# A change to a kernel

A Trainium2 kernel in Tile for eight cores. Each change is traced through the code before it is run; then its result is given, and at the end why.

## The inputs

From the reference program:

~~~python
kernel_name = 'mk_adaln_d1_jaxref_r4_f7cf9a'
~~~

The reference program's inputs, by name, type and shape, before any split over the cores:

~~~text
L0_attn_x: bfloat16 [4, 1024, 512]
L0_attn_ln1_g: bfloat16 [512]
L0_attn_ln1_b: bfloat16 [512]
L0_attn_ln2_g: bfloat16 [512]
L0_attn_ln2_b: bfloat16 [512]
L0_attn_tm_w: bfloat16 [512]
L0_attn_tm_u: bfloat16 [512]
L0_attn_tm_mu_r: bfloat16 [512]
L0_attn_tm_mu_k: bfloat16 [512]
L0_attn_tm_mu_v: bfloat16 [512]
L0_attn_tm_Wr: bfloat16 [512, 512]
L0_attn_tm_Wk: bfloat16 [512, 512]
L0_attn_tm_Wv: bfloat16 [512, 512]
L0_attn_tm_Wout: bfloat16 [512, 512]
L0_attn_cm_mu_r: bfloat16 [512]
L0_attn_cm_mu_k: bfloat16 [512]
L0_attn_cm_Wr: bfloat16 [512, 512]
L0_attn_cm_Wk: bfloat16 [512, 512]
L0_attn_cm_Wv: bfloat16 [512, 512]
L0_ffn_Wr: bfloat16 [8, 512]
L0_ffn_Wg: bfloat16 [8, 352, 512]
L0_ffn_Wu: bfloat16 [8, 352, 512]
L0_ffn_Wd: bfloat16 [8, 512, 352]
L0_ffn_Wsg: bfloat16 [704, 512]
L0_ffn_Wsu: bfloat16 [704, 512]
L0_ffn_Wsd: bfloat16 [512, 704]
L0_c: bfloat16 [4, 512]
L0_wmod: bfloat16 [512, 3072]
~~~

## The kernel

This version passes the check below. Parts that the changes do not touch are left out, as marked.

~~~python
import concourse.bass as bass
import concourse.tile as tile
from concourse import mybir
from concourse.libnrt import PhysicalAddress
from concourse.replica_groups import get_dma_mask_from_physical, logical_to_physical_core_id
BF = mybir.dt.bfloat16
F16 = mybir.dt.float16
F32 = mybir.dt.float32
I32 = mybir.dt.int32
U16 = mybir.dt.uint16
ALU = mybir.AluOpType
ACTF = mybir.ActivationFunctionType
AXX = mybir.AxisListType.X
ET = mybir.EngineType
AX = ("core_a", "core_b", "hbm")
AB = ("core_a", "core_b")
EPS = 1e-5
GROUPS = [list(range(8))]
R = 126
FT = [(0, 128), (128, 128), (256, 96)]
TW = ("tm_Wr", "tm_Wk", "tm_Wv", "tm_Wout", "cm_Wr", "cm_Wk", "cm_Wv")
def input_shard_spec():
    s = {"L0_attn_x": (AB, None, None), "L0_c": (AB, None)}
    for w in TW:
        s["L0_attn_" + w] = (AB, "hbm")
    for w in ("Wg", "Wu", "Wd"):
        s["L0_ffn_" + w] = (AX, None, None)
    s["L0_ffn_Wsg"] = ("hbm", AB)
    s["L0_ffn_Wsu"] = ("hbm", AB)
    s["L0_ffn_Wsd"] = (AB, "hbm")
    return s
def kernel(tc, ins, outs):
    nc = tc.nc
    out = outs[0]
# ... lines 35 to 41 stand in the diff
        pool = lambda n, b=1: es.enter_context(tc.sbuf_pool(name=n, bufs=b))
        cp, wp, ap_, kp = pool("const"), pool("wts"), pool("act"), pool("work", 2)
        ps = es.enter_context(tc.psum_pool(name="ps", bufs=3))
        pt_cm = tc.psum_pool(name="pt", bufs=1)
        pt = pt_cm.__enter__()
        ep_cm = tc.sbuf_pool(name="early", bufs=1)
        ep = ep_cm.__enter__()
# ... lines 49 to 68 stand in the diff
        for i, v in enumerate(vecA):
            SP.dma_start(out=vrowA[i:i + 1, :], in_=A(v)[:].unsqueeze(0))
        SP.dma_start(out=vrowA[6:8, :], in_=xin[0, bass.ds((pid % 2) * 510, 2), :])
        for i in range(3, 7):
            SP.dma_start(out=nat1[:, i, :], in_=A(TW[i])[:, :])
        vrowB = ep.tile([12, 512], BF, name="vrowB")
        for i, v in enumerate(vecB):
            SP.dma_start(out=vrowB[i:i + 1, :], in_=A(v)[:].unsqueeze(0))
        SP.dma_start(out=vrowB[4:12, :], in_=Fw("Wr")[:, :])
        ns = ap_.tile([128, 2052], BF, tag="xa", name="ns")
        natg = ns[:, 0:768].rearrange("p (i f n) -> p i f n", i=2, f=3)
        natsd = ns[:, 768:1120]
        for i, w in enumerate(("Wsg", "Wsu")):
            SP.dma_start(out=natg[:, i, 0:2, :], in_=Fw(w)[0:256, :].rearrange("(a p) n -> p a n", p=128))
            SP.dma_start(out=natg[0:96, i, 2, :], in_=Fw(w)[256:352, :])
        SP.dma_start(out=natsd, in_=Fw("Wsd")[:, :])
        natm = ep.tile([128, 2, 3, 512], BF, name="natm")
        natd = ap_.tile([128, 2052], BF, tag="h2T", name="natd")[:, 0:1408].rearrange("p (a n) -> p a n", a=4)
        for i, w in enumerate(("Wg", "Wu")):
            SP.dma_start(out=natm[:, i, 0:2, :], in_=Fw(w)[0, 0:256, :].rearrange("(a p) n -> p a n", p=128))
            SP.dma_start(out=natm[0:96, i, 2, :], in_=Fw(w)[0, 256:352, :])
        SP.dma_start(out=natd, in_=Fw("Wd")[0, :, :].rearrange("(a p) n -> p a n", p=128))
        ident = cp.tile([128, 128], BF, name="ident")
        G.memset(ident[:], 0.0)
        G.affine_select(out=ident[:], in_=ident[:], compare_op=ALU.not_equal, fill=1.0, base=0,
                        pattern=[[-1, 128]], channel_multiplier=1)
        mhalf = cp.tile([128, 8], F32, name="mhalf")
        G.memset(mhalf[:], -0.5)
        onesm = cp.tile([128, 128], F32, name="onesm")
        G.memset(onesm[:], 1.0 / 512)
        mtab = cp.tile([128, 8], F32, name="mtab")
        G.memset(mtab[:], 0.0)
        G.memset(mtab[:, 1:8:2], 1.0)
        maskc = cp.tile([128, 1], F32, name="maskc")
# ... lines 103 to 108 stand in the diff
                        pattern=[[1, 128]], channel_multiplier=-1)
        io = lambda t, pat, **kw: G.iota(t, pat, allow_small_or_imprecise_dtypes=True, **kw)
# ... lines 111 to 117 stand in the diff
        io(it64[:], [[1, 64]], base=0, channel_multiplier=0)
        val4 = cp.tile([128, 2], F32, name="val4")
        io(val4[:], [[512, 2]], base=0, channel_multiplier=4)
        pidx = cp.tile([128, 1], I32, name="pidx")
        io(pidx[:], [[0, 1]], base=0, channel_multiplier=1)
        plo = cp.tile([128, 2], I32, name="plo")
        V.tensor_scalar(plo[:, 0:1], pidx[:], 15, None, ALU.bitwise_and)
        V.tensor_scalar(plo[:, 1:2], pidx[:], 4, None, ALU.arith_shift_right)
        plof = cp.tile([128, 2], F32, name="plof")
        V.tensor_copy(plof[:], plo[:])
        Qm = cp.tile([128, 128], F16, name="Qm")
        V.tensor_scalar(Qm[:], it16[:].rearrange("p a b -> p (a b)"), plof[:, 0:1], None, ALU.is_equal)
        R8 = cp.tile([128, 8], F32, name="R8")
        V.tensor_scalar(R8[:], iota8[:], plof[:, 1:2], None, ALU.is_equal)
        src1 = ep.tile([128, 3, 256], BF, name="src1")
        src2 = ep.tile([128, 4, 256], BF, name="src2")
        src3 = ep.tile([128, 1088], BF, name="src3")
        src4 = ep.tile([128, 4352], BF, name="src4")
        dst1 = wp.tile([128, 8, 768], BF, name="dst1")
        dst2 = wp.tile([128, 8, 1024], BF, name="dst2")
        dst3 = wp.tile([128, 8, 1088], BF, name="dst3")
        dst4 = wp.tile([128, 8, 4352], BF, name="dst4")
# ... lines 140 to 145 left out
        def src_2():
            p = tp()
            for i in range(4):
                for j in range(2):
                    PE.transpose(p[:, (i * 2 + j) * 128:(i * 2 + j + 1) * 128], nat1[:, 3 + i, j * 128:(j + 1) * 128], ident[:])
            S.copy(src2[:].rearrange("p a b -> p (a b)"), p[:])
        def src_3():
            p = tp()
            for i in range(2):
                for f, (f0, fn) in enumerate(FT):
                    PE.transpose(p[:, i * 352 + f0:i * 352 + f0 + fn], natg[0:fn, i, f, :], ident[0:fn, 0:fn])
            S.copy(src3[:, 0:704], p[:, 0:704])
            p = tp()
            for f, (f0, fn) in enumerate(FT):
                PE.transpose(p[0:fn, f * 128:(f + 1) * 128], natsd[:, f0:f0 + fn], ident[:])
            S.copy(src3[:, 704:960], p[:, 0:256])
            S.copy(src3[0:96, 960:1088], p[0:96, 256:384])
        def src_4():
            for i in range(2):
                for k2_ in range(2):
                    p = tp()
                    for kk in range(2):
                        k = k2_ * 2 + kk
                        for f, (f0, fn) in enumerate(FT):
                            PE.transpose(p[:, kk * 352 + f0:kk * 352 + f0 + fn], natm[0:fn, i, f, k * 128:(k + 1) * 128], ident[0:fn, 0:fn])
                    S.copy(src4[:, i * 1408 + k2_ * 704:i * 1408 + (k2_ + 1) * 704], p[:, 0:704])
            for f, (f0, fn) in enumerate(FT):
                p = tp()
                for dt in range(4):
                    PE.transpose(p[0:fn, dt * 128:(dt + 1) * 128], natd[:, dt, f0:f0 + fn], ident[:])
# ... lines 176 to 181 stand in the diff
        vcB = cp.tile([128, 4, 4], F32, name="vcB")
        wrT = cp.tile([128, 4, 8], BF, name="wrT")
        pv = tp()
# ... lines 185 to 200 stand in the diff
                return vcA[:, k, i:i + 1]
# ... lines 202 to 218 stand in the diff
        def lhs2(w, ct, dt):
            o = w * 256 + (ct % 2) * 128
            return dst2[:, dt * 2 + ct // 2, o:o + 128]
        def row2(w, ct):
# ... lines 223 to 228 stand in the diff
        V.tensor_mul(sc[:], sg[:], ccol[:])
        scb = cp.tile([128, 4, 128], BF, name="scb")
        V.tensor_copy(scb[:], sc[:].unsqueeze(2).to_broadcast([128, 4, 128]))
        def mod_row(src):
            p = mm()
            for k in range(4):
                PE.matmul(p[:], scb[:, k, :], src[:, k, :], start=(k == 0), stop=(k == 3))
            return p
        def mod_cols(dst, src):
            p = mm()
            for j in range(4):
                for k in range(4):
                    PE.matmul(p[:, j:j + 1], src[:, k, j * 128:(j + 1) * 128], sc[:, k:k + 1], start=(k == 0), stop=(k == 3))
# ... lines 242 to 262 stand in the diff
            V.tensor_mul(e[:, :, n:2 * n], e[:, :, 0:n], e[:, :, 0:n])
            p = mm()
            for k in range(4):
                PE.matmul(p[:, 0:2 * n], onesm[:], e[:, k, 0:2 * n], start=(k == 0), stop=(k == 3))
            m = kp.tile([128, 4], F32, tag="hm_", name="hm_")
            V.tensor_copy(m[:, 0:2 * n], p[:, 0:2 * n])
            q = kp.tile([128, 2], F32, tag="hq", name="hq")
            V.tensor_mul(q[:, 0:n], m[:, 0:n], m[:, 0:n])
            V.tensor_sub(q[:, 0:n], m[:, n:2 * n], q[:, 0:n])
            G.tensor_scalar(q[:, 0:n], q[:, 0:n], EPS, None, ALU.add)
            G.tensor_tensor(q[:, 0:n], q[:, 0:n], mhalf[:, 0:n], ALU.pow)
            z = kp.tile([128, 4, 2], F32, tag="hz", name="hz")
            V.tensor_sub(z[:, :, 0:n], src, m[:, 0:n].unsqueeze(1).to_broadcast([128, 4, n]))
            V.tensor_mul(dst, z[:, :, 0:n], q[:, 0:n].unsqueeze(1).to_broadcast([128, 4, n]))
        def transposed(pz, z, u):
            for k in range(4):
                PE.transpose(pz[:, k * 256 + u * 128:k * 256 + (u + 1) * 128], z[:, k * 128:(k + 1) * 128], ident[:])
        h_sb = ap_.tile([128, 4, 512], BF, tag="h_sb", name="h_sb")
        hT = ap_.tile([128, 4, 514], BF, tag="hT", name="hT")
        xrk = big(0)[:].rearrange("p (a k n) -> p a k n", a=2, k=4)
        xvr = big(1)[:].rearrange("p (a k n) -> p a k n", a=2, k=4)
        xr, xk, xv, rw = xrk[:, 0], xrk[:, 1], xvr[:, 0], xvr[:, 1]
# ... lines 285 to 301 stand in the diff
        def halo1():
            zt = cp.tile([128, 4, 2], F32, name="zt")
            halo_norm(zt[:], vcA[:, :, 6:8], 2)
            V.tensor_mul(zt[:], zt[:], mcol[:, 4:8].unsqueeze(2).to_broadcast([128, 4, 2]))
            V.tensor_add(hraw[:], zt[:], mcol[:, 0:4].unsqueeze(2).to_broadcast([128, 4, 2]))
            halo_norm(zt[:], hraw[:], 2)
            V.tensor_mul(zt[:], zt[:], vcA[:, :, 0:1].to_broadcast([128, 4, 2]))
            V.tensor_add(zt[:], zt[:], vcA[:, :, 1:2].to_broadcast([128, 4, 2]))
            V.tensor_scalar(hT[:, :, 0:2], zt[:], maskc[:], None, ALU.mult)
        def mixes(dsts, srcT, mus, lo, n, soff):
            dl = kp.tile([128, 4, 258], BF, tag="dl", name="dl")
            for k in range(4):
                cur, prv = srcT[:, k, lo + soff:lo + soff + n], srcT[:, k, lo + soff - 1:lo + soff - 1 + n]
                V.tensor_sub(dl[:, k, 0:n], cur, prv)
                for d, mu in zip(dsts, mus):
                    V.scalar_tensor_tensor(d[:, k, lo:lo + n], dl[:, k, 0:n], vc(mu, k), prv, ALU.mult, ALU.add)
        def s1b(g):
            lo, n = (0, 257) if g == 0 else (257, 256)
            mixes((xr, xk, xv), hT, ("tm_mu_r", "tm_mu_k", "tm_mu_v"), lo, n, 1)
            for dt in range(4):
                pr, pk, pv_ = mm(), mm(), ma()
                for w, (p, src) in enumerate(((pr, xr), (pk, xk), (pv_, xv))):
# ... lines 324 to 326 left out
                S.activation(rs_[:, 0:n], pr[:, 0:n], ACTF.Sigmoid)
                ks_ = kp.tile([128, 257], BF, tag="sk", name="sk")
                S.activation(ks_[:, 0:n], pk[:, 0:n], ACTF.Sigmoid, bias=ub[:, dt:dt + 1])
                vs_ = kp.tile([128, 257], BF, tag="sv", name="sv")
                V.tensor_mul(vs_[:, 0:n], pv_[:, 0:n], ks_[:, 0:n])
                V.tensor_mul(rw[:, dt, lo:lo + n], vs_[:, 0:n], rs_[:, 0:n])
            if g == 0:
                p = mm()
                for dt in range(4):
                    for ct in range(4):
                        PE.matmul(p[:, dt:dt + 1], lhs2(0, ct, dt), rw[:, ct, 0:1], start=(ct == 0), stop=(ct == 3))
                xah = cp.tile([128, 4, 1], F32, name="xah")
                V.tensor_add(xah[:, :, 0], hraw[:, :, 1], p[:, 0:4])
                zh = cp.tile([128, 4, 1], F32, name="zh")
                halo_norm(zh[:], xah[:], 1)
                V.tensor_mul(zh[:], zh[:], vcB[:, :, 0:1])
                V.tensor_add(zh[:], zh[:], vcB[:, :, 1:2])
                V.tensor_scalar(h2T[:, :, 0:1], zh[:], maskc[:], None, ALU.mult)
            pz = tp()
            for u in range(2):
                tt = g * 2 + u
                p = ma()
# ... lines 349 to 369 stand in the diff
                t = lp.tile([128, 4, 512], BF, tag="wmx", name="wmx")
# ... lines 371 to 377 stand in the diff
                    mod_cols(mcol[:, 4 + 4 * i:8 + 4 * i], t)
            gbc = cp.tile([128, 4], BF, name="gbc")
            mod_cols(gbc[:], wms[3])
            clampg(mcol[:, 16:20], gbc[:], [128, 4])
            V.tensor_scalar(mcol[:, 12:16], mcol[:, 12:16], 1.0, None, ALU.add)
        k2 = ap_.tile([128, 4, 514], BF, tag="hT", name="k2")
        def s2(g):
            lo = g * 256
            mixes((xr, xk), h2T, ("cm_mu_r", "cm_mu_k"), lo, 256, 1)
            for dt in range(4):
                p = mm()
                for ct in range(4):
                    PE.matmul(p[:, 0:256], lhs2(2, ct, dt), xk[:, ct, lo:lo + 256], start=(ct == 0), stop=(ct == 3))
                rk = kp.tile([128, 256], BF, tag="rk", name="rk")
                S.activation(rk[:], p[:, 0:256], ACTF.Relu)
                V.tensor_mul(k2[:, dt, lo:lo + 256], rk[:], rk[:])
            pz = tp()
            for u in range(2):
                tt = g * 2 + u
                tk = slice(tt * 128, (tt + 1) * 128)
                p = ma()
                for ct in range(4):
                    PE.matmul(r4(p), xr[:, ct, tk], row2(1, ct), start=(ct == 0), stop=(ct == 3))
                r2 = kp.tile([128, 512], BF, tag="r2", name="r2")
                S.activation(r2[:], p[:], ACTF.Sigmoid)
# ... lines 403 to 418 stand in the diff
        def router(g):
            hm = hms[g]
            t_ = lambda shape, dt_, name: ap_.tile(shape, dt_, name=f"{name}{g}")
            p = mm()
            for u in range(2):
                for k in range(4):
                    PE.matmul(p[:, u * 8:u * 8 + 8], hm[:, u * 128:(u + 1) * 128, k], wrT[:, k, :], start=(k == 0), stop=(k == 3))
            lg = t_([128, 2, 8], F32, "lg")
# ... lines 427 to 434 left out
            M = t_([128, 2, 2, 8], BF, "M")
            for c in range(2):
                V.tensor_tensor(M[:, c], iota8[:].unsqueeze(1).to_broadcast([128, 2, 8]),
                                ixf[:, :, c:c + 1].to_broadcast([128, 2, 8]), ALU.is_equal)
            Ms = t_([128, 2, 8], BF, "Ms")
            V.tensor_add(Ms[:], M[:, 0], M[:, 1])
# ... lines 441 to 448 left out
            cnt = t_([128, 9], F32, "cnt")
            V.tensor_scalar(cnt[:, 0:8], posn[:, 16:24], 1.0, float(R), ALU.max, ALU.min)
            V.reduce_max(cnt[:, 8:9], posn[:, 16:24], axis=AXX)
            cnti = t_([128, 9], I32, "cnti")
            V.tensor_copy(cnti[:], cnt[:])
            ov = t_([128, 16], F32, "ov")
            V.tensor_scalar(ov[:], posn[:, 0:16], R - 0.5, 4096.0, ALU.is_ge, ALU.mult)
            V.tensor_add(ov[:], ov[:], posn[:, 0:16])
            pb = t_([128, 2, 8], F32, "pb")
            V.tensor_add(pb[:], ov[:].rearrange("p (u e) -> p u e", u=2), base128[:].unsqueeze(1).to_broadcast([128, 2, 8]))
            sm_ = t_([128, 2, 2, 8], F32, "smk")
            for c in range(2):
                V.tensor_mul(sm_[:, c], M[:, c], pb[:])
            sl = t_([128, 4], F32, "sl")
            V.reduce_sum(sl[:], sm_[:].rearrange("p c u e -> p (c u) e"), axis=AXX)
            si = t_([128, 3, 4], I32, "si")
            V.tensor_copy(si[:, 0], sl[:])
# ... lines 466 to 468 left out
            V.tensor_copy(sf[:], si[:, 1:3])
            p = mm()
            for c in range(2):
                for u in range(2):
                    j = c * 2 + u
                    a = kp.tile([128, 128], BF, tag="dA", name="dA", bufs=4)
                    V.tensor_scalar(a[:], it16[:].rearrange("p a b -> p (a b)"), sf[:, 0, j:j + 1], None, ALU.is_equal)
                    b = kp.tile([128, 64], BF, tag="dB", name="dB", bufs=4)
# ... lines 477 to 483 stand in the diff
            idx = t_([128, 96], U16, "idx")
            V.tensor_copy(idx[:], p[:, 0:96])
            d = t_([128, 2, 8], F32, "dd")
            V.tensor_sub(d[:], m8[:], m8[:, :, 0:1].to_broadcast([128, 2, 8]))
            e1 = t_([128, 2, 8], F32, "e1")
            e2 = t_([128, 2, 8], F32, "e2")
            S.activation(e1[:], d[:], ACTF.Sigmoid)
            S.activation(e2[:], d[:], ACTF.Sigmoid, scale=-1.0)
            V.reciprocal(e2[:], e2[:])
            V.tensor_mul(e1[:], e1[:], e2[:])
            sm2 = t_([128, 2], F32, "sm2")
            V.reduce_sum(sm2[:], e1[:], axis=AXX)
# ... lines 496 to 507 stand in the diff
                V.tensor_mul(wg[:], r["M"][:, 1], r["w"][:, :, 1:2].to_broadcast([128, 2, 8]))
                V.tensor_add(wf[:], wf[:], wg[:])
                acc = fp.tile([128, 2, 512], F32, tag="wmx", name="acc")
                V.memset(acc[:], 0.0)
                for e in range(8):
                    gu = fp.tile([128, 3, 256], BF, tag="fgu", name="fgu")
                    for f, (f0, fn) in enumerate(FT):
                        pg, pu = mm(), mm()
                        for k in range(4):
                            PE.matmul(pg[0:fn, 0:256], dst4[:, e, k * 352 + f0:k * 352 + f0 + fn], hm[:, :, k], start=(k == 0), stop=(k == 3))
                        for k in range(4):
                            PE.matmul(pu[0:fn, 0:256], dst4[:, e, 1408 + k * 352 + f0:1408 + k * 352 + f0 + fn], hm[:, :, k], start=(k == 0), stop=(k == 3))
                        sl = fp.tile([128, 256], BF, tag="fsl", name="fsl")
                        S.activation(sl[0:fn, :], pg[0:fn, 0:256], ACTF.Silu)
                        V.tensor_mul(gu[0:fn, f, :], sl[0:fn, :], pu[0:fn, 0:256])
                    for u in range(2):
                        p = mm()
                        for f, (f0, fn) in enumerate(FT):
                            PE.matmul(p[:], gu[0:fn, f, u * 128:(u + 1) * 128], dst4[0:fn, e, 2816 + f * 512:2816 + (f + 1) * 512], start=(f == 0), stop=(f == 2))
# ... lines 527 to 533 stand in the diff
            gu = late.tile([128, 2, 3, 256], BF, tag="sgu", name=f"sgu{g}")
            for hh in range(2):
                for f, (f0, fn) in enumerate(FT):
                    pp = mm()
                    for j in range(2):
                        for k in range(4):
                            PE.matmul(pp[0:fn, j * 256:(j + 1) * 256], dst3[:, k * 2 + hh, j * 352 + f0:j * 352 + f0 + fn], hm[:, :, k], start=(k == 0), stop=(k == 3))
                    sl = late.tile([128, 256], BF, tag="sl", name="sl", bufs=2)
                    S.activation(sl[0:fn, :], pp[0:fn, 0:256], ACTF.Silu)
                    V.tensor_mul(gu[0:fn, hh, f, :], sl[0:fn, :], pp[0:fn, 256:512])
            for u in range(2):
                tt = g * 2 + u
                p = mm()
                for hh in range(2):
                    for f, (f0, fn) in enumerate(FT):
                        PE.matmul(r4(p), gu[0:fn, hh, f, u * 128:(u + 1) * 128], dst3[0:fn, hh:8:2, 704 + f * 128:704 + (f + 1) * 128],
                                  start=(hh == 0 and f == 0), stop=(hh == 1 and f == 2))
                t = kp.tile([128, 512], BF, tag="t2", name="t2")
                V.tensor_mul(t[:], p[:], gb[:])
# ... lines 553 to 564 stand in the diff
                PE.move_shape([r0, r1], [[(4, n)], [(1, n)]])
                pg, pu, py = banks[2 * (e % 2)], banks[2 * (e % 2) + 1], banks[4]
                for j, p in enumerate((pg, pu)):
                    for f, (f0, fn) in enumerate(FT):
# ... lines 569 to 575 stand in the diff
                V.tensor_mul(gu[:].rearrange("p f n -> p (f n)"), sl[:], pu[:, 0:3 * R])
                for dt in range(4):
                    for f, (f0, fn) in enumerate(FT):
                        PE.matmul(py[:, dt * R:(dt + 1) * R].shape_from_register(r1),
# ... lines 580 to 619 stand in the diff
        r1 = router(1)
        outA = ap_.tile([128, 2052], BF, tag="xa", name="outA")
        outT = [outA[:, t * 512:(t + 1) * 512] for t in range(4)]
        pt_cm.__exit__(None, None, None)
# ... lines 624 to 637 stand in the diff
                    if rank == 0:
                        if g == 0:
                            cc.wait_entry_barrier(synchronizes=[land[:, :, :, :]])
                        due = sum(get_dma_mask_from_physical(logical_to_physical_core_id(arm.logical + i, arm.node_id_4), dst).bit_count()
# ... lines 642 to 660 stand in the diff
~~~

## The check

Each version is built for the chip and then run in the instruction-level simulator with its race detector on. The run must end, and the outputs must be finite and agree with the reference within bounds. A version can fail by a data race, a semaphore race, a deadlock, NaN or inf, wrong values, a read of memory that it has not written, or a refusal by the build. The simulator fills memory that was never written with NaN and refuses most reads of bytes that still belong to an earlier tile. Tile gives a tile its slot at its first write; tiles of one tag take their slots in the order in which the code first writes them, while other ready work may be reordered; a deadlock over slots is found when the kernel is built.

## Change 1, to the kernel above

~~~diff
--- before.py
+++ after.py
@@ -35,7 +35,6 @@
     A = lambda n: ins["L0_attn_" + n]
     Fw = lambda n: ins["L0_ffn_" + n]
     V, S, G, PE, SP = nc.vector, nc.scalar, nc.gpsimd, nc.tensor, nc.sync
-    pid = nc.sync.partition_id()
     import contextlib
     es = contextlib.ExitStack()
     with es:
@@ -49,20 +48,22 @@
         mm = lambda: ps.tile([128, 512], F32, tag="mm", name="mm")
         ma = lambda: pt.tile([128, 512], F32, tag="ma", name="ma", bufs=2)
         tp = lambda: pt.tile([128, 1024], BF, tag="tp", name="tp", bufs=3)
+        big = lambda i: ap_.tile([128, 4112], BF, tag=f"big{i}", name=f"big{i}")
+        crow = ep.tile([1, 512], BF, name="crow")
+        S.dma_start(out=crow[:], in_=ins["L0_c"][:, :])
+        wm = big(1)[:, 0:4096].rearrange("p (k n) -> p k n", k=4)
+        wmod = ins["L0_wmod"][:, :].rearrange("(k p) n -> p k n", p=128)
+        S.dma_start(out=wm[:, :, 512:1024], in_=wmod[:, :, 512:1024])
+        S.dma_start(out=wm[:, :, 0:512], in_=wmod[:, :, 0:512])
+        nat1 = ep.tile([128, 7, 256], BF, name="nat1")
+        for i in range(3):
+            SP.dma_start(out=nat1[:, i, :], in_=A(TW[i])[:, :])
+        pid = nc.sync.partition_id()
         x_sb = ap_.tile([128, 4, 512], BF, name="x_sb")
         xin = A("x")
         for g in range(2):
             SP.dma_start(out=x_sb[:, 2 * g:2 * g + 2, :],
                          in_=xin[0, bass.ds((pid % 2) * 512 + g * 256, 256), :].rearrange("(t p) d -> p t d", p=128))
-        crow = ep.tile([1, 512], BF, name="crow")
-        S.dma_start(out=crow[:], in_=ins["L0_c"][:, :])
-        big = lambda i: ap_.tile([128, 4112], BF, tag=f"big{i}", name=f"big{i}")
-        wm = big(1)[:, 0:4096].rearrange("p (k n) -> p k n", k=4)
-        wmod = ins["L0_wmod"][:, :].rearrange("(k p) n -> p k n", p=128)
-        S.dma_start(out=wm, in_=wmod[:, :, 0:1024])
-        nat1 = ep.tile([128, 7, 256], BF, name="nat1")
-        for i in range(3):
-            SP.dma_start(out=nat1[:, i, :], in_=A(TW[i])[:, :])
         vecA = ("ln1_g", "ln1_b", "tm_mu_r", "tm_mu_k", "tm_mu_v", "tm_u")
         vecB = ("ln2_g", "ln2_b", "cm_mu_r", "cm_mu_k")
         vrowA = ep.tile([8, 512], BF, name="vrowA")
@@ -103,6 +104,8 @@
         SP.dma_start(out=maskc[:], in_=mtab[:, bass.ds(pid, 1)])
         onesb = cp.tile([128, 128], BF, name="onesb")
         G.memset(onesb[:], 1.0)
+        zerob = cp.tile([128, 128], BF, name="zerob")
+        G.memset(zerob[:], 0.0)
         tri = cp.tile([128, 128], BF, name="tri")
         G.memset(tri[:], 1.0)
         G.affine_select(out=tri[:], in_=tri[:], compare_op=ALU.is_gt, fill=0.0, base=0,
@@ -111,7 +114,7 @@
         iota8 = cp.tile([128, 8], F32, name="iota8")
         io(iota8[:], [[1, 8]], base=0, channel_multiplier=0)
         base128 = cp.tile([128, 8], F32, name="base128")
-        io(base128[:], [[128, 8]], base=0, channel_multiplier=0)
+        io(base128[:].rearrange("p (a b) -> p a b", a=4), [[256, 4], [R, 2]], base=0, channel_multiplier=0)
         it16 = cp.tile([128, 8, 16], BF, name="it16")
         io(it16[:], [[0, 8], [1, 16]], base=0, channel_multiplier=0)
         it64 = cp.tile([128, 64], BF, name="it64")
@@ -176,6 +179,8 @@
                 S.copy(src4[0:fn, 2816 + f * 512:2816 + (f + 1) * 512], p[0:fn, 0:512])
         G.memset(src3[96:128, 960:1088], 0.0)
         G.memset(src4[96:128, 2816 + 1024:4352], 0.0)
+        warm = cp.tile([128, 1], F32, name="warm")
+        S.activation(warm[:], mhalf[:, 0:1], ACTF.Sigmoid)
         src_1()
         ccol = cp.tile([128, 4], F32, name="ccol")
         vcA = cp.tile([128, 4, 8], F32, name="vcA")
@@ -185,16 +190,18 @@
         for k in range(4):
             PE.transpose(pv[:, 2 * k:2 * k + 1], crow[:, k * 128:(k + 1) * 128], ident[0:1, 0:1])
         V.tensor_copy(ccol[:], pv[:, 0:8:2])
-        pv = tp()
-        for k in range(4):
-            PE.transpose(pv[:, k * 8:k * 8 + 8], vrowA[:, k * 128:(k + 1) * 128], ident[0:8, 0:8])
-        V.tensor_copy(vcA[:], pv[:, 0:32].rearrange("p (k v) -> p k v", k=4))
-        src_2()
-        pv = tp()
-        for k in range(4):
-            PE.transpose(pv[:, k * 12:k * 12 + 12], vrowB[:, k * 128:(k + 1) * 128], ident[0:12, 0:12])
-        V.tensor_copy(vcB[:], pv[:, 0:48].rearrange("p (k v) -> p k v", k=4)[:, :, 0:4])
-        V.tensor_copy(wrT[:], pv[:, 0:48].rearrange("p (k v) -> p k v", k=4)[:, :, 4:12])
+        def vecs_a():
+            pv = tp()
+            for k in range(4):
+                PE.transpose(pv[:, k * 8:k * 8 + 8], vrowA[:, k * 128:(k + 1) * 128], ident[0:8, 0:8])
+            V.tensor_copy(vcA[:], pv[:, 0:32].rearrange("p (k v) -> p k v", k=4))
+            V.tensor_scalar(ub[:], vcA[:, :, 5], 18.420680743952367, None, ALU.add)
+        def vecs_b():
+            pv = tp()
+            for k in range(4):
+                PE.transpose(pv[:, k * 12:k * 12 + 12], vrowB[:, k * 128:(k + 1) * 128], ident[0:12, 0:12])
+            V.tensor_copy(vcB[:], pv[:, 0:48].rearrange("p (k v) -> p k v", k=4)[:, :, 0:4])
+            V.tensor_copy(wrT[:], pv[:, 0:48].rearrange("p (k v) -> p k v", k=4)[:, :, 4:12])
         def vc(name, k):
             if name in vecA:
                 i = vecA.index(name)
@@ -202,17 +209,6 @@
             i = vecB.index(name)
             return vcB[:, k, i:i + 1]
         ub = cp.tile([128, 4], F32, name="ub")
-        V.tensor_scalar(ub[:], vcA[:, :, 5], 18.420680743952367, None, ALU.add)
-        src_3()
-        src_4()
-        with tc.collective(replica_groups=GROUPS, shared_outs=[dst1[:], dst2[:], dst3[:], dst4[:]], sems=8) as cc:
-            linc = G.remote_dma_broadcast_local_sem_inc
-            for i, (d, s_) in enumerate(((dst1, src1), (dst2, src2), (dst3, src3), (dst4, src4))):
-                sap = s_[:].rearrange("p a b -> p (a b)") if len(s_.shape) == 3 else s_[:]
-                inc = cc.remote_dma_broadcast_einops(d[:], sap, remote_sem=cc.sems[i], repeat="R p f -> S p R f",
-                                                     local_sem=cc.sems[4 + i])
-                cc.wait_inc(cc.sems[4 + i], linc, acquire_for_writing=[s_[:]])
-                cc.wait_inc(cc.sems[i], inc, acquire=[d[:]])
         def lhs1(w, ct, dt):
             o = w * 256 + (ct % 2) * 128
             return dst1[:, dt * 2 + ct // 2, o:o + 128]
@@ -223,6 +219,15 @@
             o = w * 256 + (ct % 2) * 128
             return dst2[:, ct // 2:8:2, o:o + 128]
         r4 = lambda p: p[:].rearrange("p (a b) -> p a b", a=4)
+        cc_cm = tc.collective(replica_groups=GROUPS, shared_outs=[dst1[:], dst2[:], dst3[:], dst4[:]], sems=8)
+        cc1 = cc_cm.__enter__()
+        def gather(i, d, s_):
+            sap = s_[:].rearrange("p a b -> p (a b)") if len(s_.shape) == 3 else s_[:]
+            inc = cc1.remote_dma_broadcast_einops(d[:], sap, remote_sem=cc1.sems[i], repeat="R p f -> S p R f",
+                                                  local_sem=cc1.sems[4 + i])
+            cc1.wait_inc(cc1.sems[4 + i], G.remote_dma_broadcast_local_sem_inc, acquire_for_writing=[s_[:]])
+            cc1.wait_inc(cc1.sems[i], inc, acquire=[d[:]])
+        gather(0, dst1, src1)
         sg = cp.tile([128, 4], F32, name="sg")
         S.activation(sg[:], ccol[:], ACTF.Sigmoid)
         sc = cp.tile([128, 4], BF, name="sc")
@@ -242,21 +247,25 @@
             V.tensor_copy(dst, p[:, 0:4])
         s_bc = ep.tile([128, 512], BF, name="s_bc")
         a_bc = ep.tile([128, 512], BF, name="a_bc")
+        S.activation(a_bc[:], mod_row(wm[:, :, 512:1024])[:], ACTF.Identity, bias=1.0)
         S.copy(s_bc[:], mod_row(wm[:, :, 0:512])[:])
-        S.activation(a_bc[:], mod_row(wm[:, :, 512:1024])[:], ACTF.Identity, bias=1.0)
         mcol = cp.tile([128, 20], F32, name="mcol")
         mod_cols(mcol[:, 0:4], wm[:, :, 0:512])
         mod_cols(mcol[:, 4:8], wm[:, :, 512:1024])
         V.tensor_scalar(mcol[:, 4:8], mcol[:, 4:8], 1.0, None, ALU.add)
-        def norm(dst, src):
-            st = kp.tile([128, 6], F32, tag="st", bufs=6, name="st")
-            V.bn_stats(st[:], src)
-            mv = kp.tile([128, 2], F32, tag="mv", bufs=6, name="mv")
-            V.bn_aggr(mv[:], st[:])
-            rs = kp.tile([128, 1], F32, tag="rs", bufs=6, name="rs")
-            G.tensor_scalar(rs[:], mv[:, 1:2], EPS, None, ALU.add)
-            G.tensor_tensor(rs[:], rs[:], mhalf[:, 0:1], ALU.pow)
-            V.tensor_scalar(dst, src, mv[:, 0:1], rs[:], ALU.subtract, ALU.mult)
+        def norm2(dsts, srcs):
+            mv = kp.tile([128, 2, 2], F32, tag="mv", bufs=4, name="mv")
+            for u in range(2):
+                st = kp.tile([128, 6], F32, tag="st", bufs=6, name="st")
+                V.bn_stats(st[:], srcs[u])
+                V.bn_aggr(mv[:, u, :], st[:])
+            rs = kp.tile([128, 2], F32, tag="rs", bufs=4, name="rs")
+            G.tensor_scalar(rs[:], mv[:, :, 1], EPS, None, ALU.add)
+            G.tensor_tensor(rs[:], rs[:], mhalf[:, 0:2], ALU.pow)
+            nm = kp.tile([128, 1], F32, tag="nm", bufs=4, name="nm")
+            V.scalar_tensor_tensor(nm[:], mv[:, 1, 0:1], -1.0, rs[:, 1:2], ALU.mult, ALU.mult)
+            S.activation(dsts[1], srcs[1], ACTF.Identity, bias=nm[:], scale=rs[:, 1:2])
+            V.tensor_scalar(dsts[0], srcs[0], mv[:, 0, 0:1], rs[:, 0:1], ALU.subtract, ALU.mult)
         def halo_norm(dst, src, n):
             e = kp.tile([128, 4, 4], F32, tag="he", name="he")
             V.tensor_copy(e[:, :, 0:n], src)
@@ -285,17 +294,17 @@
         xa = ap_.tile([128, 2052], BF, tag="xa", name="xa")[:, 0:2048].rearrange("p (t d) -> p t d", t=4)
         h2T = ap_.tile([128, 2052], BF, tag="h2T", name="h2T")[:].rearrange("p (k n) -> p k n", k=4)
         hraw = cp.tile([128, 4, 2], F32, name="hraw")
+        zt2 = lambda: kp.tile([128, 2, 512], BF, tag="z", name="z", bufs=2)
         def s1a(g):
             pz = tp()
-            for u in range(2):
-                tt = g * 2 + u
-                z = kp.tile([128, 512], BF, tag="z", name="z")
-                norm(z[:], x_sb[:, tt, :])
-                V.tensor_mul(z[:], z[:], a_bc[:])
-                V.tensor_add(h_sb[:, tt, :], z[:], s_bc[:])
-                z1 = kp.tile([128, 512], BF, tag="z1", name="z1")
-                norm(z1[:], h_sb[:, tt, :])
-                transposed(pz, z1, u)
+            z = zt2()
+            norm2([z[:, u, :] for u in range(2)], [x_sb[:, g * 2 + u, :] for u in range(2)])
+            V.tensor_mul(z[:], z[:], a_bc[:].unsqueeze(1).to_broadcast([128, 2, 512]))
+            V.tensor_add(h_sb[:, 2 * g:2 * g + 2, :], z[:], s_bc[:].unsqueeze(1).to_broadcast([128, 2, 512]))
+            z1 = zt2()
+            norm2([z1[:, u, :] for u in range(2)], [h_sb[:, g * 2 + u, :] for u in range(2)])
+            for u in range(2):
+                transposed(pz, z1[:, u], u)
             for k in range(4):
                 S.activation(hT[:, k, 2 + g * 256:258 + g * 256], pz[:, k * 256:(k + 1) * 256],
                              ACTF.Identity, bias=vc("ln1_b", k), scale=vc("ln1_g", k))
@@ -349,21 +358,23 @@
                 for ct in range(4):
                     PE.matmul(r4(p), rw[:, ct, 1 + tt * 128:129 + tt * 128], row2(0, ct), start=(ct == 0), stop=(ct == 3))
                 V.tensor_add(xa[:, tt, :], p[:], h_sb[:, tt, :])
-                z1 = kp.tile([128, 512], BF, tag="z1", name="z1")
-                norm(z1[:], xa[:, tt, :])
-                transposed(pz, z1, u)
+            z1 = zt2()
+            norm2([z1[:, u, :] for u in range(2)], [xa[:, g * 2 + u, :] for u in range(2)])
+            for u in range(2):
+                transposed(pz, z1[:, u], u)
             for k in range(4):
                 S.activation(h2T[:, k, 1 + g * 256:257 + g * 256], pz[:, k * 256:(k + 1) * 256],
                              ACTF.Identity, bias=vc("ln2_b", k), scale=vc("ln2_g", k))
         ga = cp.tile([128, 512], BF, name="ga")
         gb = cp.tile([128, 512], BF, name="gb")
         def clampg(dst, src, shape):
-            t1 = kp.tile(shape, BF, tag="z", name="cg1")
-            t2 = kp.tile(shape, BF, tag="z1", name="cg2")
-            V.scalar_tensor_tensor(t1[:], src, -1.0, src, ALU.mult, ALU.max)
-            V.tensor_scalar(t1[:], t1[:], 0.25, None, ALU.max)
-            V.tensor_scalar(t2[:], src, 0.0, 2.0, ALU.is_ge, ALU.mult)
-            V.scalar_tensor_tensor(dst, t2[:], -1.0, t1[:], ALU.add, ALU.mult)
+            t1 = kp.tile(shape, BF, tag="r2", name="cg1")
+            t2 = kp.tile(shape, BF, tag="t2", name="cg2")
+            G.tensor_scalar(t2[:], src, 0.0, 2.0, ALU.is_ge, ALU.mult)
+            G.tensor_scalar(t2[:], t2[:], -1.0, None, ALU.add)
+            G.tensor_tensor(t1[:], src, t2[:], ALU.mult)
+            G.tensor_scalar(t1[:], t1[:], 0.25, None, ALU.max)
+            G.tensor_tensor(dst, t1[:], t2[:], ALU.mult)
         def late_mod(lp):
             wms = []
             for i in range(4):
@@ -371,7 +382,7 @@
                 SP.dma_start(out=t[:], in_=wmod[:, :, 1024 + i * 512:1536 + i * 512])
                 wms.append(t)
                 if i in (0, 3):
-                    raw = kp.tile([128, 512], BF, tag="base", name="raw")
+                    raw = kp.tile([128, 512], BF, tag="raw", name="raw", bufs=1)
                     S.copy(raw[:], mod_row(t)[:])
                     clampg((ga, gb)[i // 3][:], raw[:], [128, 512])
                 else:
@@ -403,16 +414,15 @@
                 p = mm()
                 for ct in range(4):
                     PE.matmul(r4(p), k2[:, ct, tk], row2(3, ct), start=(ct == 0), stop=(ct == 3))
-                base = kp.tile([128, 512], BF, tag="base", name="base")
-                V.tensor_mul(base[:], xa[:, tt, :], ga[:])
-                V.tensor_add(base[:], base[:], x_sb[:, tt, :])
-                V.tensor_mul(r2[:], r2[:], ga[:])
                 t = kp.tile([128, 512], BF, tag="t2", name="t2")
                 V.tensor_mul(t[:], p[:], r2[:])
-                V.tensor_add(x1[:, tt, :], t[:], base[:])
-                z1 = kp.tile([128, 512], BF, tag="z1", name="z1")
-                norm(z1[:], x1[:, tt, :])
-                transposed(pz, z1, u)
+                V.tensor_add(t[:], t[:], xa[:, tt, :])
+                V.tensor_mul(t[:], t[:], ga[:])
+                V.tensor_add(x1[:, tt, :], t[:], x_sb[:, tt, :])
+            z1 = zt2()
+            norm2([z1[:, u, :] for u in range(2)], [x1[:, g * 2 + u, :] for u in range(2)])
+            for u in range(2):
+                transposed(pz, z1[:, u], u)
             for k in range(4):
                 S.activation(hms[g][:, :, k], pz[:, k * 256:(k + 1) * 256],
                              ACTF.Identity, bias=mcol[:, 8 + k:9 + k], scale=mcol[:, 12 + k:13 + k])
@@ -477,7 +487,7 @@
                     V.tensor_scalar(b[:], it64[:], sf[:, 1, j:j + 1], val4[:, u:u + 1], ALU.is_equal, ALU.mult)
                     PE.matmul(p[:, 0:64], a[:], b[:], start=(j == 0), stop=(j == 3))
             s4 = t_([128, 4], F32, "s4")
-            V.tensor_scalar(s4[:], sl[:], 1023.0, 4.0, ALU.min, ALU.mult)
+            V.tensor_scalar(s4[:], sl[:], 1023.0, 2.0, ALU.min, ALU.mult)
             rb = t_([128, 4, 8], F16, "rb")
             V.tensor_mul(rb[:], s4[:].unsqueeze(2).to_broadcast([128, 4, 8]), R8[:].unsqueeze(1).to_broadcast([128, 4, 8]))
             PE.matmul(p[:, 64:96], Qm[:], rb[:].rearrange("p a b -> p (a b)"), start=True, stop=True)
@@ -496,12 +506,19 @@
             V.reciprocal(sm2[:], sm2[:])
             w = t_([128, 2, 2], F32, "w")
             V.tensor_mul(w[:], e1[:, :, 0:2], sm2[:].unsqueeze(2).to_broadcast([128, 2, 2]))
-            return dict(M=M, w=w, cnti=cnti, idx=idx)
-        def overflow(g, r, fp):
-            flag = nc.values_load(r["cnti"][0:1, 8:9], engines=[ET.PE, ET.Activation, ET.DVE], min_val=0, max_val=256,
+            return dict(M=M, w=w, cnt=cnt, cnti=cnti, idx=idx)
+        def overflow(rr, fp):
+            most = cp.tile([128, 1], F32, name="most")
+            V.tensor_max(most[:], rr[0]["cnt"][:, 8:9], rr[1]["cnt"][:, 8:9])
+            mosti = cp.tile([128, 1], I32, name="mosti")
+            V.tensor_copy(mosti[:], most[:])
+            flag = nc.values_load(mosti[0:1, 0:1], engines=[ET.PE, ET.Activation, ET.DVE], min_val=0, max_val=256,
                                   skip_runtime_bounds_check_because="a count of the 256 tokens of a half")
-            hm = hms[g]
             with tc.If(flag > R):
+                for g in range(2):
+                    dense(g, rr[g], fp, (bases, x1)[g])
+        def dense(g, r, fp, base):
+                hm = hms[g]
                 wf = fp.tile([128, 2, 8], F32, tag="wf", name="wf")
                 wg = fp.tile([128, 2, 8], F32, tag="wg", name="wg")
                 V.tensor_mul(wf[:], r["M"][:, 0], r["w"][:, :, 0:1].to_broadcast([128, 2, 8]))
@@ -527,7 +544,7 @@
                         V.scalar_tensor_tensor(acc[:, u, :], p[:], wf[:, u, e:e + 1], acc[:, u, :], ALU.mult, ALU.add)
                 for u in range(2):
                     V.tensor_mul(acc[:, u, :], acc[:, u, :], gb[:])
-                    V.tensor_add(x1[:, g * 2 + u, :], x1[:, g * 2 + u, :], acc[:, u, :])
+                    V.tensor_add(base[:, g * 2 + u, :], base[:, g * 2 + u, :], acc[:, u, :])
                 V.memset(r["w"][:], 0.0)
         def shared(g):
             hm = hms[g]
@@ -553,12 +570,15 @@
                 V.tensor_add(bases[:, tt, :], t[:], x1[:, tt, :])
         def sparse(g, r, banks):
             hm = hms[g]
-            y = big(g)[:, 0:4096].rearrange("p (e n k) -> p e n k", e=8, k=4)
-            hmf = hm[:]
-            G.memset(y[:, :, R:128, :], 0.0)
+            yt = big(g)
+            y = yt[:, 0:4096].rearrange("p (j a n i) -> p j i a n", j=2, a=4, i=2)
+            G.memset(yt[:, 0:4096].rearrange("p (a n i) -> p a n i", a=8, i=2)[:, :, 2 * R:256, :], 0.0)
             for e in range(8):
-                hg = late.tile([128, 128, 4], BF, tag="hg", name="hg", bufs=3)
-                G.indirect_copy(hg[:, 0:R, :], hmf, r["idx"][:, e * 8:(e + 1) * 8], i_know_this_is_slow=True)
+                if e % 2 == 0:
+                    hgp = late.tile([128, 2 * R, 4], BF, tag="hg", name="hg", bufs=2)
+                    G.indirect_copy(hgp[:], hm[:], r["idx"][:, e * 8:e * 8 + 16], i_know_this_is_slow=True)
+                hg = hgp[:, (e % 2) * R:(e % 2) * R + R, :]
+                ye = y[:, :, :, e // 2, (e % 2) * R:(e % 2) * R + R]
                 n = nc.values_load(r["cnti"][0:1, e:e + 1], engines=[ET.PE], min_val=1, max_val=R,
                                    skip_runtime_bounds_check_because="clamped to 1..R by max and min")
                 r0, r1 = PE.shape_register(g * 16 + 2 * e), PE.shape_register(g * 16 + 2 * e + 1)
@@ -569,7 +589,7 @@
                         for k in range(4):
                             PE.matmul(p[:, f * R:(f + 1) * R].shape_from_register(r1),
                                       dst4[:, e, j * 1408 + k * 352 + f0:j * 1408 + k * 352 + f0 + 128],
-                                      hg[:, 0:R, k].shape_from_register(r0), start=(k == 0), stop=(k == 3))
+                                      hg[:, :, k].shape_from_register(r0), start=(k == 0), stop=(k == 3))
                 sl = late.tile([128, 3 * R], BF, tag="esl", name="esl", bufs=2)
                 S.activation(sl[:], pg[:, 0:3 * R], ACTF.Silu)
                 gu = late.tile([128, 3, R], BF, tag="egu", name="egu", bufs=2)
@@ -580,40 +600,53 @@
                                   dst4[:, e, 2816 + f * 512 + dt * 128:2816 + f * 512 + (dt + 1) * 128],
                                   gu[:, f, :].shape_from_register(r1), start=(f == 0), stop=(f == 2))
                 if e % 2 == 0:
-                    V.tensor_mul(y[:, e, 0:R, :].rearrange("p n k -> p k n"), py[:, 0:4 * R].rearrange("p (k n) -> p k n", k=4),
-                                 mcol[:, 16:20].unsqueeze(2).to_broadcast([128, 4, R]))
+                    V.tensor_mul(ye, py[:, 0:4 * R].rearrange("p (j i n) -> p j i n", j=2, i=2),
+                                 mcol[:, 16:20].rearrange("p (j i) -> p j i", j=2).unsqueeze(3).to_broadcast([128, 2, 2, R]))
                 else:
                     for dt in range(4):
-                        S.activation(y[:, e, 0:R, dt], py[:, dt * R:(dt + 1) * R], ACTF.Identity, scale=mcol[:, 16 + dt:17 + dt])
-            return y
-        def combine(g, r, y):
-            yf = y.rearrange("p e n k -> p (e n) k")
+                        S.activation(ye[:, dt // 2, dt % 2, :], py[:, dt * R:(dt + 1) * R], ACTF.Identity, scale=mcol[:, 16 + dt:17 + dt])
+            return yt
+        def picks(g, r, yt):
+            ys = []
+            for j in range(2):
+                t = late.tile([128, 512, 2], BF, tag=f"ysel{j}", name="ysel")
+                G.indirect_copy(t[:], yt[:, j * 2048:(j + 1) * 2048].rearrange("p (n i) -> p n i", i=2), r["idx"][:, 64:96], i_know_this_is_slow=True)
+                ys.append(t)
+            return ys
+        def combine(g, r, ys):
             for u in range(2):
                 tt = g * 2 + u
                 pp = []
                 for c in range(2):
-                    ys = late.tile([128, 128, 4], BF, tag="ysel", name="ysel", bufs=3)
-                    o = 64 + (c * 2 + u) * 8
-                    G.indirect_copy(ys[:], yf, r["idx"][:, o:o + 8], i_know_this_is_slow=True)
                     p = mm()
+                    o = (c * 2 + u) * 128
                     for k in range(4):
-                        PE.matmul(p[:, k * 128:(k + 1) * 128], ys[:, :, k], ident[:], start=True, stop=True)
+                        PE.matmul(p[:, k * 128:(k + 1) * 128], ys[k // 2][:, o:o + 128, k % 2], ident[:], start=True, stop=True)
                     pp.append(p)
                 t = kp.tile([128, 512], F32, tag="dl", name="cmb")
                 V.scalar_tensor_tensor(t[:], pp[0][:], r["w"][:, u, 0:1], bases[:, tt, :], ALU.mult, ALU.add)
                 V.scalar_tensor_tensor(outT[tt], pp[1][:], r["w"][:, u, 1:2], t[:], ALU.mult, ALU.add)
+        vecs_a()
         s1a(0)
         halo1()
+        src_2()
+        gather(1, dst2, src2)
         s1a(1)
+        vecs_b()
+        src_3()
+        gather(2, dst3, src3)
         s1b(0)
+        src_4()
+        gather(3, dst4, src4)
+        cc_cm.__exit__(None, None, None)
         s1b(1)
         ep_cm.__exit__(None, None, None)
         late = es.enter_context(tc.sbuf_pool(name="late", bufs=1))
         late_mod(late)
         x1 = late.tile([128, 4, 512], BF, name="x1")
         hms = [late.tile([128, 256, 4], BF, name=f"hm{g}") for g in range(2)]
+        land = nc.dram_tensor("land", [8, 4, 128, 512], BF)
         bases = ap_.tile([128, 4, 512], BF, tag="h_sb", name="bases")
-        land = nc.dram_tensor("land", [8, 4, 128, 512], BF)
         s2(0)
         r0 = router(0)
         s2(1)
@@ -624,14 +657,15 @@
         pb = es.enter_context(tc.psum_pool(name="pb", bufs=1))
         banks = [pb.tile([128, 512], F32, name=f"bank{i}") for i in range(5)]
         for b in banks:
-            V.memset(b[:], 0.0)
-        overflow(0, r0, late)
-        overflow(1, r1, late)
+            PE.matmul(b[:], zerob[:], x_sb[:, 0, :], start=True, stop=True)
+        of = out[:, :, :].rearrange("b t d -> (b t) d").rearrange("(r t p) d -> r t p d", r=8, t=4)
+        y0 = sparse(0, r0, banks)
         shared(0)
-        of = out[:, :, :].rearrange("b t d -> (b t) d").rearrange("(r t p) d -> r t p d", r=8, t=4)
+        p0 = picks(0, r0, y0)
+        overflow((r0, r1), late)
         with tc.collective(replica_groups=GROUPS, shared_outs=[land[:, :, :, :]], sems=4) as cc:
             def send(g):
-                for arm in tc.SwitchCoreId([ET.Pool]):
+                for arm in tc.SwitchCoreId([ET.Pool, ET.SP]):
                     rank = arm.logical % 8
                     dst = logical_to_physical_core_id(arm.logical - rank, arm.node_id_4)
                     pa = PhysicalAddress.from_phys(dst, node_id=arm.node_id_4)
@@ -642,19 +676,17 @@
                                   for i in range(1, 8))
                         for tt in (2 * g, 2 * g + 1):
                             cc.wait_inc(cc.sems[tt], due, acquire=[land[:, tt, :, :]])
+                            SP.dma_start(out=of[0, tt], in_=outT[tt])
+                            SP.dma_start(out=of[1:8, tt], in_=land[1:8, tt, :, :])
                     else:
                         mask = get_dma_mask_from_physical(arm.pa.phys, dst)
                         for tt in (2 * g, 2 * g + 1):
                             cc.remote_dma(land[rank, tt, :, :], outT[tt], remote_sem=cc.sems[tt],
                                           pid=pa.pnc, routing_id=pa.rid, dma_engine_mask=mask)
-                with tc.If(pid == 0):
-                    for tt in (2 * g, 2 * g + 1):
-                        SP.dma_start(out=of[0, tt], in_=outT[tt])
-                        SP.dma_start(out=of[1:8, tt], in_=land[1:8, tt, :, :])
-            y0 = sparse(0, r0, banks)
-            combine(0, r0, y0)
+            combine(0, r0, p0)
+            y1 = sparse(1, r1, banks)
             send(0)
-            y1 = sparse(1, r1, banks)
+            p1 = picks(1, r1, y1)
             shared(1)
-            combine(1, r1, y1)
+            combine(1, r1, p1)
             send(1)
~~~

### Trace

1. Hunks in order.
 - Head: `pid` is read later; `crow`, `big`, `wm` (tag `big1`, two DMAs) and `nat1` load earlier.
 - `zerob` [128,128] BF is added. `base128` becomes 256·(e//2)+126·(e%2). `warm` runs one Sigmoid.
 - `vecs_a`, `vecs_b`, `src_2`, `src_3` and `src_4` become calls placed later. `gather(i)` is split inside one collective, sems i and 4+i.
 - `a_bc` and `s_bc` swap order. `norm` becomes `norm2`, tags `mv`, `st`, `rs`, `nm`; `zt2` uses tag `z` of [128,2,512].
 - `clampg` moves to G, tags `r2` and `t2`; `raw` gets its own tag with one buffer. s2's arithmetic is regrouped.
 - `s4` factor 4 becomes 2. One overflow `If` covers both halves, with `dense` given a base.
 - `sparse` gathers in pairs and stores y in a new layout. `picks` fills `ysel0` and `ysel1`. The order at the tail changes.
 - Banks are zeroed by PE. The output DMAs move into the SwitchCoreId arm.

2. Head. Does anything use `pid` or `big` before it exists? `pid` is set before `x_sb`'s DMA, its first use. `wm[:, :, 512:1024]` and `wm[:, :, 0:512]` together cover the 1024 columns that `mod_row` and `mod_cols` read. The next `big1` tile, `xvr`, is first written by `mixes` in s1b(0), after those reads. Closed.

3. Names and first writes. `ub` is created by `ub = cp.tile(...)` and filled inside `vecs_a()`, which is called before s1a(0). `vcA` serves s1a's `vc("ln1_b", k)` and halo1. `vcB` is filled by `vecs_b()` before s1b(0) uses `vcB[:, :, 0:1]`; `wrT` is read only by the router. `warm` reads `mhalf`, whose memset is earlier.

4. Does a moved src call meet a reused slot? `ns` (tag `xa`) is read by src_3, which runs before s1b(0) writes `xa`. But `natd` has tag `h2T` with one slot, and `src_4()` now follows `s1b(0)`. In s1b(0), `V.tensor_scalar(h2T[:, :, 0:1], ...)` is the first write of the new tile, so it needs natd's release, which needs src_4's transposes. Is that a cycle?
 - src_4 needs `natm`, `natd`, `ident`, PE, S and `tp` slots. None of these depends on h2T's data.
 - Tag `tp` has 3 slots. s1b(0)'s `pz` is written first, from z1, which comes from `xa` and not from h2T. It keeps one slot until the h2T activations run.
 - src_4 makes 4+3 = 7 `tp` tiles. Two free slots turn over, each freed by its own `S.copy`; slots come from a free pool, so the held one need not be reused.
 - After the seventh tile natd is released, h2T gets its slot, and the held `pz` is drained. s1b(1)'s `pz` is later in tag order.
 The other `ma`, `mm` and `kp` tiles of s1b(0) drain without h2T. Other ready work may be reordered, so the inversion resolves. This is the point that leans most on the scheduler.

5. Gathers. Trip 0 sends src1 after src_1; trip 1 src2 after src_2; trip 3 src4 after src_4. Each waits on `cc1.sems[4+i]` and `cc1.sems[i]`, eight distinct semaphores. Could a faster peer's broadcast satisfy another wait? Broadcast i raises only sem i, and its total needs all peers. Every core runs the gathers in the same order, so a Pool wait holds nothing that a peer's earlier send needs. s1b(0) reads dst1 and dst2, acquired by gathers 0 and 1. The DMAs write only dst tiles, which no local engine writes. `ep_cm` exits after all four.

6. `norm2`. `mv[:, :, 1]` is [128,2], `rs` is [128,2] and `mhalf[:, 0:2]` fits. `nm` = −mean·rstd for u=1; ACT computes scale·in+bias as the Trainium skill states for the ACTIVATE, giving (x−mean)·rstd. u=0 uses subtract and mult. `transposed(pz, z1[:, u], u)` slices a [128,512] view. Values agree.

7. `clampg`: t2 = 2·(src≥0)−1, t1 = max(src·t2, 0.25), dst = t1·t2, the old result. The inputs `raw` and `gbc` are SBUF, so GpSimd is not shown a PSUM operand. s2: (p·r2+xa)·ga+x_sb equals the old sum apart from bf16 rounding.

8. Slot numbers. For e=0, pos 125 gives 125; e=1, pos 0 gives 126 and pos 125 gives 251; e=7 ends at 768+251 = 1019. Column is slot>>4, so pair e occupies columns 8e..8e+15, which is `idx[:, e*8:e*8+16]`; 252 of its 256 entries fill `hgp` [128,252,4]. The half for e odd starts at R. Do lines 466 to 468, left out, split the slot? `plo` and `it64` match a split into low 4 bits and slot>>4, unchanged over 0..1023. An overflowed pos is above 4096, matching no column of it64, so it cannot hit the neighbour's range.

9. y layout. `(j a n i)` gives 2·4·256·2 = 4096 columns. `ye` is [128,2,2,126] with n stride 2. Rows 252..255 of all 8 blocks are memset; rows 0..251 are written by e even and odd. `min(1023)` is row 3·256+255, a zeroed row. Index 1023·2 = 2046 stays within 2048 elements and is exact in F16, as each is an even value below 2048. `idx[:, 64:96]` has 32·16 = 512 entries, and `o = (c*2+u)*128` picks the right block. `ys[k // 2][..., k % 2]` matches `ye[:, dt // 2, dt % 2, :]`. All of `py`'s 504 columns are read, so stale columns must be finite.

10. Banks: `PE.matmul(b[:], zerob[:], x_sb[:, 0, :], start=True, stop=True)` writes all 512 columns with 0·finite = 0. Later groups start with `start=(k == 0)`, those of `py` with `start=(f == 0)`; groups within one bank run one after another, so the zero-region clearing in the Trainium skill's PSUM page does not break an open group.

11. Overflow. `most` takes both counts; `cnt` is returned. Half 0 adds to `bases`, written by shared(0) beforehand; half 1 adds to `x1`, read by shared(1) afterwards. `wf` uses w before `V.memset(r["w"][:], 0.0)`, and both combines follow. sparse(0) and picks(0) running before it use no w. All engines in `dense` are PE, ACT and DVE, the flag's engines.

12. Tail. p1 reuses `ysel0/1` with one buffer each; `combine(0)` reads p0 before `picks(1)` is coded. On rank 0 Pool waits in send(0) before picks(1), yet peers send(0) without needing rank 0's half 1. The SP DMAs follow `wait_inc(... acquire=[land...])` in the same arm, whose engines now include SP; Tile supplies the Pool to SP wait. Only rank 0 writes `of`, as before.

13. Space per partition. Late: old hg+ysel 6144, new 2·2016+2·2048 = 8128, raising the printed late total from 27776 to 29760, while the overlaid `ep` takes 29312. Peak growth there is at most 448 by the printed tiles. kp: `base` 2048 becomes `raw` 1024; z and z1 total stays 4096. cp gains 256+96. Net is about −224 bytes, so no new shortage appears.

14. Weighing: no fault was found that is certain. The riskiest access is h2T's first write ahead of natd's last read; the line closing it is `tp = ... bufs=3`, leaving two slots for src_4. Next is the pair layout, closed by the 2046 bound and the zeroed rows. The forecast is a pass, with a slot deadlock at build the main alternative.

Verdict before the run: it passes the check (chance of passing: 76 in 100).

### Result

The version passed the check.

## Why change 1 passed

A near version read memory that it had not written, or went out of bounds:

~~~text
concourse.bass_interp.WorkerFailure: Worker process crashed during simulation: 3 (exit code 1), 5 (exit code 1), 6 (exit code 1)
Worker 3 raised RuntimeError: Attempt to read data for sbuf tensor vcA_223 (id: 43) accessed memory that's uninitialized
(The other workers' errors are in this exception's `raised`, and on stderr.)
~~~

From that version to this one:

~~~diff
--- before.py
+++ after.py
@@ -627,6 +627,6 @@
                 V.scalar_tensor_tensor(t[:], pp[0][:], r["w"][:, u, 0:1], bases[:, tt, :], ALU.mult, ALU.add)
                 V.scalar_tensor_tensor(outT[tt], pp[1][:], r["w"][:, u, 1:2], t[:], ALU.mult, ALU.add)
+        vecs_a()
         s1a(0)
-        vecs_a()
         halo1()
         src_2()
~~~

The order of the added calls is what could most easily have broken. The change turns the old inline vcA fill into `vecs_a()`, so the position of that call decides whether vcA is written before it is read.

`s1a(0)` ends with `S.activation(hT[...], ..., bias=vc("ln1_b", k), scale=vc("ln1_g", k))`, and `vc` returns `vcA[:, k, i:i + 1]`. The only printed write is `V.tensor_copy(vcA[:], ...)` inside `vecs_a`. The tail calls `vecs_a()`, then `s1a(0)`, then `halo1()`, so the write is traced first and Tile makes those activations wait for it.

The near version differs only in calling `vecs_a()` after `s1a(0)`. Tile tracks dependencies through the access history in code order. A read traced before the write therefore gets no read-after-write edge, and the later write must instead wait for the read. The run then stopped with "Attempt to read data for sbuf tensor vcA_223 ... accessed memory that's uninitialized". The message names the tensor but not the instruction; the hT activations of `s1a(0)` are the only printed readers that the near version traces before the write, because `halo1()` follows `vecs_a()` in both versions. The ordering rule comes from the description of Tile and the code; the refusal to read unwritten bytes comes from the check and the message.

On a chip. No chip run of this version is shown, and a pass in the simulator leaves that open.

The trace in hindsight. The forecast was right. Step 3 decided it: `vcA` serves s1a and `vecs_a()` comes first, though step 14 ranked h2T's slot as riskiest instead.

Step 5, "Broadcast i raises only sem i", holds for the receivers; on its sender a broadcast also raises `cc1.sems[4 + i]` through `local_sem`. Its "a Pool wait" is false too of the `wait_inc` calls: here, without block_collective, they execute nothing.

Step 12, "On rank 0 Pool waits in send(0) before picks(1)": `cc.wait_entry_barrier` is a Pool wait, but the `wait_inc` calls are not; the SP DMAs reading `land` wait for `due`. For the count `due`, "Tile supplies the Pool to SP wait" fails likewise.

The pass settles step 4's slot doubt for the build. Step 8 rested on left-out lines for the slot split. The space sums of step 13 recount correctly.

To carry over. When inline setup of a shared tile is wrapped in a function and called later, check that the call stands in code before every reader, including readers reached through a helper such as `vc`, because Tile orders a read only after writes already traced.
